# A change to a kernel

A Trainium2 kernel in Tile. Each change is traced through the code before it is run; then its result is given, and at the end why.

## The inputs

From the reference program:

~~~python
kernel_name = 'mk_perceiver_d2_seqx_r4_8e91da'
~~~

The reference program's inputs, by name, type and shape:

~~~text
x: float32 [32, 64, 256]
ctx_1024: float32 [32, 1601, 256]
mask_BxS2_ik0: int32 [32, 1601]
L0_xattn_wq: float32 [256, 256]
L0_xattn_bq: float32 [256]
L0_xattn_wk: float32 [256, 256]
L0_xattn_bk: float32 [256]
L0_xattn_wv: float32 [256, 256]
L0_xattn_bv: float32 [256]
L0_xattn_wo: float32 [256, 256]
L0_xattn_bo: float32 [256]
L0_attn_basis_q: float32 [32, 256]
L0_attn_phase_q: float32 [256, 32]
L0_attn_amp_q: float32 [256, 32]
L0_attn_basis_k: float32 [32, 256]
L0_attn_phase_k: float32 [256, 32]
L0_attn_amp_k: float32 [256, 32]
L0_attn_basis_v: float32 [32, 256]
L0_attn_phase_v: float32 [256, 32]
L0_attn_amp_v: float32 [256, 32]
L0_attn_basis_o: float32 [32, 256]
L0_attn_phase_o: float32 [256, 32]
L0_attn_amp_o: float32 [256, 32]
L0_ffn_Wg: float32 [256, 1]
L0_ffn_Wq: float32 [256, 256]
L0_ffn_Wk: float32 [256, 256]
L0_ffn_Wv: float32 [256, 256]
L0_ffn_Wo: float32 [256, 256]
L1_xattn_q_w: float32 [256, 256]
L1_xattn_q_b: float32 [256]
L1_xattn_k_w: float32 [256, 256]
L1_xattn_k_b: float32 [256]
L1_xattn_v_w: float32 [256, 256]
L1_xattn_v_b: float32 [256]
L1_attn_ln_gamma: float32 [256]
L1_attn_ln_beta: float32 [256]
L1_attn_w_qkv: float32 [256, 3072]
L1_attn_w_out: float32 [1024, 256]
L1_attn_log_temp: float32 [1]
L1_ffn_Wq: float32 [256, 512]
L1_ffn_bq: float32 [512]
L1_ffn_bn_gamma: float32 [64]
L1_ffn_bn_beta: float32 [64]
L1_ffn_sub_key0: float32 [32, 32]
L1_ffn_sub_key1: float32 [32, 32]
L1_ffn_expert_down: float32 [256, 256]
L1_ffn_expert_up: float32 [256, 256]
~~~

## The kernel

This version passes the check below. Parts that the changes do not touch are left out, as marked.

~~~python
import math
from contextlib import ExitStack
import concourse.bass as bass
import concourse.tile as tile
from concourse import bass_isa, mybir
from concourse._compat import with_exitstack
from concourse.masks import make_identity
F32 = mybir.dt.float32
F32R = mybir.dt.float32r
BF16 = mybir.dt.bfloat16
I32 = mybir.dt.int32
AF = mybir.ActivationFunctionType
ALU = mybir.AluOpType
AX = mybir.AxisListType
PSUM = bass.MemoryType.PSUM
DRAM = bass.MemoryType.DRAM
P = 128
NB, NQ, D = 32, 64, 256
NT = NB * NQ // P
NTOK = NB * NQ
NG = NB // 4
NK = 1601
NCH = (NK + P - 1) // P
NKP = NCH * P
NKE = NK + 1
KEYGROUPS = [(0, 3), (3, 3), (6, 3), (9, 2), (11, 2)]
KG = 3 * P
NATGROUPS = [(0, 401), (401, 400), (801, 400), (1201, 400)]
PARTS = (0, 0, 0, 1, 1, 2)
QPARTS = (0, 1, 2, 0, 1, 0)
NH = 32
INNER = 1024
MAGIC = 12582912.0
NEG = -1.0e30
def drain(steps):
    while True:
        try:
            next(steps)
        except StopIteration as end:
            return end.value
class Kernel:
    def __init__(self, ctx, tc, ins, out):
# ... lines 43 to 45 left out
        self.const = ctx.enter_context(tc.tile_pool(name="const", bufs=1))
        self.X = self.const.tile([P, NT, D], F32, tag="X", name="X")
        self.ident = self.const.tile([P, P], F32, tag="ident", name="ident")
        make_identity(nc, self.ident)
        self.identb = self.const.tile([P, P], BF16, tag="identb", name="identb")
        nc.vector.tensor_copy(self.identb, self.ident)
        self.mhalf = self.const.tile([P, 64], F32, tag="mhalf", name="mhalf")
        nc.gpsimd.memset(self.mhalf, -0.5)
        self.sc = ctx.enter_context(tc.tile_pool(name="sa1_sc", bufs=1))
        keep = ctx.enter_context(tc.tile_pool(name="keep", bufs=1, space=DRAM))
        self.hd = keep.tile([P, NT, D], F32, tag="hd", name="hd")
        self.wid = keep.tile([2, P, 3 * INNER], BF16, tag="wid", name="wid")
        self.wod = keep.tile([P, 8, D], BF16, tag="wod", name="wod")
        self.mh = self.const.tile([P, NT], F32, tag="mh", name="mh")
    def evac(self, dst, src):
        self.flip ^= 1
        if self.flip:
            self.nc.scalar.copy(dst, src)
        else:
            self.nc.vector.tensor_copy(dst, src)
    def load_natural(self, dst, src):
        self.nc.sync.dma_start(dst, src.rearrange("(n p) m -> p n m", p=P))
    def load_cols(self, pool, src, n, name):
        t = pool.tile([P, n], F32, tag=name, name=name)
        with self.nc.allow_non_contiguous_dma(reason="a bias, once"):
            self.nc.sync.dma_start(t, src.rearrange("(n p) -> p n", p=P))
        return t
    def load_row(self, pool, src, n, name):
        t = pool.tile([P, n], F32, tag=name, name=name)
        self.nc.sync.dma_start(t, src.unsqueeze(0).to_broadcast([P, n]))
        return t
    def load_weight(self, pool, name):
        w = pool.tile([P, 2, D], F32, tag=name, name=name)
        self.load_natural(w, self.ins[name])
        return w
    def load_weight_T(self, pool, ps, name):
        raw = pool.tile([P, 2, D], F32, tag="wraw", name=f"raw_{name}", bufs=2)
        self.load_natural(raw, self.ins[name])
        w = pool.tile([P, 2, D], F32, tag=name, name=name)
        for ic in range(2):
            tp = ps.tile([P, 512], F32, tag="mm", name=f"tp_{name}_{ic}")
            for oc in range(2):
                self.nc.tensor.transpose(
                    tp[:, oc * P : (oc + 1) * P], raw[:, oc, ic * P : (ic + 1) * P], self.ident
                )
            self.evac(w[:, ic, :], tp[:, :D])
        return w
    def inv_sqrt(self, pool, var, eps, name):
        nc = self.nc
        shape = list(var.shape)
        v = pool.tile(shape, F32, tag="isq_v", name=f"{name}_v")
        y = pool.tile(shape, F32, tag="isq_y", name=f"{name}_y")
        t = pool.tile(shape, F32, tag="isq_t", name=f"{name}_t")
# ... lines 99 to 106 left out
    def norm_stats(self, pool, src, name):
        nc = self.nc
        st = pool.tile([P, NT, 6], F32, tag="ln_st", name=f"{name}_st")
        mv = pool.tile([P, NT, 2], F32, tag="ln_mv", name=f"{name}_mv")
        for t in range(NT):
            nc.vector.bn_stats(st[:, t, :], src[:, t, :])
            nc.vector.bn_aggr(mv[:, t, :], st[:, t, :])
        return mv, self.inv_sqrt(pool, mv[:, :, 1], 1e-5, name)
    def layernorm_T(self, pool, ps, dst, name):
        nc = self.nc
        mv, rstd = self.norm_stats(pool, self.X, name)
        for g in range(4):
            xn = pool.tile([P, 4, D], F32, tag="ln_xn", name=f"{name}_xn{g}", bufs=2)
# ... lines 120 to 125 left out
            for cc in range(2):
                tp = ps.tile([P, 512], F32, tag="mm", name=f"{name}_tp{g}_{cc}")
# ... lines 128 to 132 left out
    def project(self, ps, w, xT, col, n, name):
        t = ps.tile([P, 512], F32, tag="mm", name=name)
        for cc in range(2):
            self.nc.tensor.matmul(
                t[:, :n], w[:, cc, col : col + P], xT[:, cc, :], start=(cc == 0), stop=(cc == 1)
            )
        return t
    def power(self, pool, v, name):
        nc = self.nc
        shape = list(v.shape)
        y = pool.tile(shape, F32, tag="rq_y", name=f"{name}_y")
        t = pool.tile(shape, F32, tag="rq_t", name=f"{name}_t")
        nc.gpsimd.tensor_tensor(y, v, self.mhalf[:, : shape[1]], ALU.pow)
        nc.gpsimd.tensor_tensor(t, y, y, ALU.mult)
        nc.gpsimd.tensor_tensor(t, t, v, ALU.mult)
        nc.gpsimd.tensor_scalar(t, t, -0.5, 1.5, ALU.mult, ALU.add)
        nc.gpsimd.tensor_tensor(y, y, t, ALU.mult)
        return y
    def rsqrt(self, pool, var, eps, name):
        v = pool.tile(list(var.shape), F32, tag="rq_v", name=f"{name}_v")
        self.nc.gpsimd.tensor_scalar(v, var, eps, None, ALU.add)
        return self.power(pool, v, name)
    def split_fp32r(self, pool, src, name, tag):
        nc = self.nc
        hi = pool.tile(list(src.shape), F32R, tag=f"{tag}_hi", name=f"{name}_hi")
        lo = pool.tile(list(src.shape), F32R, tag=f"{tag}_lo", name=f"{name}_lo")
        nc.vector.tensor_copy(hi, src)
        nc.vector.tensor_tensor(lo, src, hi.bitcast(F32), ALU.subtract)
        return hi, lo
    def cosine(self, pool, dst, ph, name, tags):
# ... lines 163 to 167 left out
        n = pool.tile(shape, F32, tag=tags[0], name=f"{name}_n")
        r = pool.tile(shape, F32, tag=tags[1], name=f"{name}_r")
# ... lines 170 to 177 left out
    WNAMES = (
# ... lines 179 to 181 left out
    def load_x(self, t, n):
        xin = self.ins["x"].rearrange("b q d -> (b q) d").rearrange("(t p) d -> p t d", p=P)
        self.nc.sync.dma_start(self.X[:, t : t + n, :], xin[:, t : t + n, :])
    def biases(self, wp, n, which):
        b = self.WNAMES[n][3]
        got = []
        for x in which:
            full = self.ins[b % x if n else b + x]
            if x == "v":
                got.append(self.load_row(wp, full, D, f"b{x}{n}"))
            else:
                got.append(self.load_cols(wp, full, 2, f"b{x}{n}"))
        return got
    def stream_setup(self, wp, bg, bank):
# ... lines 196 to 201 left out
        self.wT = wp.tile([P, D], F32, tag="wT", name="wT")
        self.woT = wp.tile([NH, D], F32, tag="woT", name="woT")
        self.basT = wp.tile([P, 2, P], F32, tag="basT", name="basT")
        ph = bg.tile([P, 2, 4 * NH], F32, tag="kz", name="ph")
        am = bg.tile([P, 2, 4 * NH], F32, tag="pT", name="am")
        bas = bg.tile([P, D], F32, tag="kT", name="bas")
# ... lines 208 to 215 left out
        self.own = wp.tile([P, 8], F32, tag="own", name="own")
# ... lines 217 to 219 left out
        self.blk = wp.tile([P, P], F32, tag="blk", name="blk")
# ... lines 221 to 223 left out
        self.blkb = wp.tile([P, P], BF16, tag="blkb", name="blkb")
        nc.vector.tensor_copy(self.blkb, self.blk)
        yield
        self.eye = wp.tile([P, NQ], F32, tag="eye", name="eye")
        nc.vector.tensor_tensor(self.eye, self.ident[:, :64], self.ident[:, 64:], ALU.add)
        tri = bg.tile([P, P], F32, tag="oT", name="tri")
# ... lines 230 to 234 left out
        self.tri = wp.tile([P, NQ], F32, tag="tri", name="tri64")
# ... lines 236 to 238 left out
        self.v2 = wp.tile([P, 4, 8, 32], F32, tag="v2", name="v2")
        nc.gpsimd.memset(self.v2, 0.0)
        nc.gpsimd.memset(self.v2[:, :, :, 16:17], 1.0)
        w = bg.tile([P, 2, 4 * NH], F32, tag="e", name="w_holo")
# ... lines 243 to 260 left out
        for cc in range(2):
# ... lines 262 to 266 left out
        for c0 in (0, half):
            n = min(half, NK - c0)
            mi = bg.tile([NB, half], I32, tag="kz", name=f"mi{c0}")
# ... lines 270 to 272 left out
            mf = bg.tile([NB, half], BF16, tag="pT", name=f"mf{c0}")
# ... lines 274 to 276 left out
    def temperature(self):
        nc, sc = self.nc, self.sc
        lt = sc.tile([P, 1], F32, tag="lt", name="sa1_lt")
# ... lines 280 to 284 left out
        tr = sc.tile([P, 1], F32, tag="tr", name="sa1_tr")
        tg = sc.tile([P, 1], F32, tag="tg", name="sa1_tg")
# ... lines 287 to 295 left out
    def affine_grids(self, bg):
        nc = self.nc
        self.gb = []
        for i, x in enumerate(("gamma", "beta")):
# ... lines 300 to 305 left out
            m = self.sc.tile([P, 1], F32, tag="gb_m", name=f"sa1_{x}_m")
# ... lines 307 to 309 left out
            t = bg.tile([P, D], F32, tag="sp", name=f"sa1_{x}_t")
# ... lines 311 to 315 left out
    def weight_pieces(self, which):
        if which == "L1_attn_w_qkv":
            return [
                (self.ins[which][i * P : (i + 1) * P, c : c + 256], self.wid[i, :, c : c + 256])
                for i in range(2) for c in range(0, 3 * INNER, 256)
            ]
        return [
            (
                self.ins[which][i * P : (i + 1) * P, :], self.wod[:, i, :]
            )
            for i in range(8)
        ]
    def weight_max(self, bg, which, got):
        nc = self.nc
        for i, (src, _) in enumerate(self.weight_pieces(which)):
            shape = [P] + list(src.shape)[1:]
            w = bg.tile(shape, F32, tag="sp", name=f"{which}_a{i}")
# ... lines 333 to 340 left out
    def weight_grid(self, which, got):
        m = self.all_max(self.sc, got, f"{which}_am")
        yield
        yield
        self.wscale[which] = yield from self.grid_steps(self.sc, m, f"{which}_g")
        yield
    def weight_round(self, bg, which):
        nc = self.nc
        for i, (src, dst) in enumerate(self.weight_pieces(which)):
            shape = [P] + list(src.shape)[1:]
            w = bg.tile(shape, F32, tag="sp", name=f"{which}_b{i}")
# ... lines 352 to 354 left out
            r = bg.tile(shape, BF16, tag="spr", name=f"{which}_r{i}")
# ... lines 356 to 361 left out
    def twice_normed(self, small, bg, t):
        nc = self.nc
        h = bg.tile([P, D], F32, tag="sp", name=f"sa1_h{t}")
        for i, src in enumerate((self.X[:, t, :], h)):
            name = f"sa1_n{i}_{t}"
            st = small.tile([P, 2, 6], F32, tag="st", name=f"{name}_st")
            mv = small.tile([P, 2, 2], F32, tag="mv", name=f"{name}_mv")
# ... lines 369 to 383 left out
    def stream(self):
        nc, tc, ins = self.nc, self.tc, self.ins
        with ExitStack() as ctx:
            def pool(tag, bufs=1, **kw):
                return ctx.enter_context(tc.tile_pool(name=f"st_{tag}", bufs=bufs, **kw))
# ... lines 389 to 405 left out
            self.rows = dram.tile([NB, 3, NKP], BF16, tag="rows", name="rows")
            self.wscale = {}
            acc = ps_a.tile([P, 8, NQ], F32, tag="acc", name="acc")
            nc.vector.memset(acc, 0.0)
            def layer(b):
                return b // NB
            def nrows(b):
                return (96, 98) if layer(b) == 0 else (97, 99)
            banks = [0, 0]
            def bank(name):
                banks[0] += 1
                banks[1] ^= 1
                return ps_m.tile([P, 512], F32, tag=f"mm{banks[1]}", name=name)
            def normed(g, name):
                x = self.X[:, 2 * g : 2 * g + 2, :]
                st = small.tile([P, 2, 6], F32, tag="st", name=f"{name}_st{g}")
                mv = small.tile([P, 2, 2], F32, tag="mv", name=f"{name}_mv{g}")
                for t in range(2):
                    nc.vector.bn_stats(st[:, t, :], x[:, t, :])
                    nc.vector.bn_aggr(mv[:, t, :], st[:, t, :])
                rstd = self.rsqrt(small, mv[:, :, 1], 1e-5, f"{name}_rs{g}")
                yield
                yield
                xn = bg.tile([P, 2, D], F32, tag="xn", name=f"{name}_xn{g}")
                for t in range(2):
                    nc.vector.tensor_scalar(
                        xn[:, t, :], x[:, t, :], mv[:, t, 0:1], rstd[:, t : t + 1],
                        ALU.subtract, ALU.mult,
                    )
                yield
                tp = bank(f"{name}_xt{g}")
                for cc in range(2):
                    for t in range(2):
                        nc.tensor.transpose(
                            tp[:, (2 * cc + t) * P : (2 * cc + t + 1) * P],
                            xn[:, t, cc * P : (cc + 1) * P], self.ident,
                        )
                xT = bg.tile([P, 2, 2 * P], F32, tag="xT", name=f"{name}_xT{g}")
                nc.scalar.copy(xT, tp.rearrange("p (c n) -> p c n", c=2))
                yield
                return xT
            def project(dst, w, xT, name):
                t = bank(name).rearrange("p (c n) -> p c n", c=2)
                for oc in range(2):
                    for cc in range(2):
                        nc.tensor.matmul(
                            t[:, oc, :], w[:, cc, oc * P : (oc + 1) * P], xT[:, cc, :],
                            start=(cc == 0), stop=(cc == 1),
                        )
                return t
            qsts = {}
            def queries(n, g):
# ... lines 458 to 462 left out
                qf = bg.tile([P, 2, 2 * P], F32, tag="qf", name=f"{name}_qf{g}")
# ... lines 464 to 469 left out
                qs = bg.tile([P, 3, 2, 2 * P], BF16, tag="e", name=f"{name}_qs{g}")
# ... lines 471 to 476 left out
                qd = dq.tile([3, D, 2 * P], BF16, tag="qd", name=f"{name}_qd{g}")
# ... lines 478 to 480 left out
                q = kq.tile([P, 16, 2 * P], BF16, tag="qst", name=f"{name}_qst{g}")
# ... lines 482 to 492 left out
            def heads_out(raw, name, f=""):
# ... lines 494 to 499 left out
                rs = small.tile([P, 16], F32, tag="rs", name=f"{name}_rc")
                nc.vector.reciprocal(rs, tp[:, :, 16])
                o = bg.tile([P, 16, 16], F32, tag=f + "o", name=f"{name}_o")
# ... lines 503 to 507 left out
            def flipped(o, name, f=""):
                tp = bank(f"{name}_oT").rearrange("p (c n) -> p c n", n=P)
                for c in range(2):
                    nc.tensor.transpose(tp[:, c, :], o[:, c * P : (c + 1) * P], self.ident)
                oT = bg.tile([P, 2, P], F32, tag=f + "oT", name=f"{name}_oTs")
                nc.scalar.copy(oT, tp[:, :2, :])
                yield
                return oT
            def finish(n, t):
                name = f"xa{n}_{t}"
                raw = bg.tile([P, 8, NQ], F32, tag="fraw", name=f"{name}_raw")
# ... lines 519 to 537 left out
            def attention(g, name, qT, kT, mask, out):
                def own_keys(t, c):
                    kz = bg.tile([P, 2, 8, NQ], F32, tag="kz", name=f"{name}_kz{g}_{t}_{c}")
                    for b in range(2):
                        nc.gpsimd.tensor_tensor(
                            kz[:, b],
                            kT[:, c, (2 * t + b) * NQ : (2 * t + b + 1) * NQ]
                            .unsqueeze(1).to_broadcast([P, 8, NQ]),
                            self.own.unsqueeze(2).to_broadcast([P, 8, NQ]), ALU.mult,
                        )
                        yield
                    return kz
                for t in range(2):
                    e = bg.tile([P, 2, 8, NQ], F32, tag="e", name=f"{name}_e{g}_{t}")
                    kz = yield from own_keys(t, 0)
                    for c in range(2):
# ... lines 554 to 567 left out
                        mx = small.tile([P, 8], F32, tag="mx8", name=f"{name}_mx{g}_{t}_{c}")
# ... lines 569 to 577 left out
                    pT = bg.tile([P, 8, P], F32, tag="pT", name=f"{name}_pT{g}_{t}")
# ... lines 579 to 599 left out
                    raw = bg.tile([P, 8, NQ], F32, tag="kz", name=f"{name}_raw{g}_{t}")
# ... lines 601 to 620 left out
            def self0(g):
# ... lines 622 to 628 left out
                rT = bg.tile([3 * NH, 2 * P], F32, tag="oT", name=f"sa0_rT{g}")
# ... lines 630 to 637 left out
                qT = bg.tile([P, 2, 2 * P], F32, tag="qf", name=f"sa0_qT{g}")
# ... lines 639 to 646 left out
                kT = bg.tile([P, 2, 2 * P], F32, tag="kT", name=f"sa0_kT{g}")
# ... lines 648 to 651 left out
                def out(t, oT):
# ... lines 653 to 658 left out
                    ro = bg.tile([NH, P], F32, tag="ro", name=f"sa0_rs{g}_{t}")
# ... lines 660 to 667 left out
            def ffn0(g):
# ... lines 669 to 676 left out
                def two(tag):
                    return small.tile([P, 2], F32, tag=f"ff_{tag}", name=f"ff0_{tag}{g}")
                def wide(tag, dt=F32):
                    return bg.tile([P, 2, NQ], dt, tag=f"ff_{tag}", name=f"ff0_{tag}{g}")
# ... lines 681 to 726 left out
                qT = bg.tile([P, 2, 2 * P], F32, tag="qf", name=f"ff0_qT{g}")
# ... lines 728 to 730 left out
                kT = bg.tile([P, 2, 2 * P], F32, tag="kT", name=f"ff0_kT{g}")
# ... lines 732 to 736 left out
                def out(t, oT):
                    ao = bank(f"ff0_ao{g}_{t}")
                    for c in range(2):
                        nc.tensor.matmul(
                            ao[:, :D], oT[:, c, :], self.wff[3][:, c, :],
                            start=(c == 0), stop=(c == 1),
                        )
                    x = self.X[:, 2 * g + t, :]
                    nc.vector.scalar_tensor_tensor(
                        x, ao[:, :D], gsel[:, t : t + 1], x, ALU.mult, ALU.add
                    )
                    yield
                yield from attention(g, "ff0", qT, kT, mask, out)
            def load(b, g):
                c0, n = KEYGROUPS[g]
                raw = inp.tile([P, 2, KG], F32, tag="raw", name=f"raw{b}_{g}")
                nc.sync.dma_start(
                    raw[:, :, : n * P],
                    ins["ctx_1024"][b % NB, :, c0 * P : (c0 + n) * P].rearrange(
                        "(c p) n -> p c n", p=P
                    ),
                )
                return raw
            def split(b, g, raw):
                n = KEYGROUPS[g][1] * P
                hi = inp.tile([P, 2, KG], F32R, tag="chi", name=f"chi{b}_{g}")
                lo = inp.tile([P, 2, KG], F32R, tag="clo", name=f"clo{b}_{g}")
                nc.vector.tensor_copy(hi[:, :, :n], raw[:, :, :n])
                nc.gpsimd.tensor_tensor(
                    lo[:, :, :n], raw[:, :, :n], hi[:, :, :n].bitcast(F32), ALU.subtract
                )
                return hi, lo
            kds, vs, ksts = {}, {}, {}
            seq = [(b, g) for b in range(2 * NB) for g in range(len(KEYGROUPS))]
            def weight(n, x):
                raw = inp.tile([P, 2, D], F32, tag="raw", name=f"wraw{n}_{x}")
                self.load_natural(raw, ins[self.WNAMES[n][x]])
                return raw
            def cut(raw, n, x):
                return self.split_fp32r(wp, raw, f"w{n}_{x}", f"w{x}")
            def projections():
# ... lines 778 to 782 left out
                for i, (b, g) in enumerate(seq):
# ... lines 784 to 793 left out
                    if g == 0:
                        kds[b] = dkv.tile([3, D, NKP], BF16, tag="kd", name=f"kd{b}")
                        vs[b] = []
                    v = vp_.tile(
# ... lines 798 to 806 left out
                    ks = work.tile([P, 3, 2, KG], BF16, tag="ks", name=f"ks{b}_{g}")
                    r = work.tile([P, 2, KG], F32, tag="kr", name=f"kr{b}_{g}", bufs=1)
# ... lines 809 to 854 left out
            PER_BATCH = sum(
                12 * max(min(n * P, NKE - c0 * P), P) + 6 * D * n for c0, n in KEYGROUPS
            )
            def fetch(u):
                b, q4 = divmod(u, 4)
                first, NA = (1, 98) if layer(b) == 0 else (0, 99)
                k = kp_.tile([P, 4, NKE], BF16, tag="kst", name=f"kst{u}")
# ... lines 862 to 873 left out
            def tokens(u):
                b, q4 = divmod(u, 4)
                return qsts[b // 4], 4 * q4, slice((b % 4) * NQ, (b % 4 + 1) * NQ)
            def maxima(u):
                q, h0, tok = tokens(u)
                k = ksts[u]
                NR, NA = nrows(u // 4)
                mx = small.tile([P, 2, 4], F32, tag="mx", name=f"mx{u}")
                mm = small.tile([P, 2, 3], BF16, tag="mm", name=f"mm{u}")
                nc.gpsimd.memset(mm[:, :, 0:1], 1.0)
                for p in range(2):
                    for g, (k0, n) in enumerate(NATGROUPS):
                        sp = ps_n.tile([P, 512], F32, tag="sp", name=f"sp{u}_{p}_{g}")
# ... lines 887 to 893 left out
                neg = small.tile([P, 2], F32, tag="neg", name=f"neg{u}")
# ... lines 895 to 898 left out
                rp = ps_t.tile([P, 512], F32, tag="tp", name=f"rp{u}")
# ... lines 900 to 909 left out
            def probabilities(u, i):
                q, h0, tok = tokens(u)
                k = ksts[u]
                NA = nrows(u // 4)[1]
                two = min(2, NCH - 2 * i)
                m = min(P, NK - 2 * i * P)
                sp = ps_t.tile([P, 2, 4, NQ], F32, tag="tp", name=f"tp{u}_{i}")
# ... lines 917 to 923 left out
                e = pt.tile([P, 2, 4, NQ], F32, tag="e", name=f"e{u}_{i}")
                nc.scalar.activation(e[:m, :two], sp[:m, :two], AF.Exp)
                return e
            def weighted(u, i, e):
                b, q4 = divmod(u, 4)
                slot = 2 * q4 + b % 2
                v = vs[b]
                for c in range(2 * i, min(2 * i + 2, NCH)):
                    m = min(P, NK - c * P)
                    for h in range(4):
                        nc.tensor.matmul(
                            acc[32 * h : 32 * h + 17, slot, :], v[c][:m, 4 * q4 + h, :],
                            e[:m, c - 2 * i, h, :], start=(c == 0), stop=(c == NCH - 1),
                        )
            NU = 2 * NB * 4
            proj = projections()
            made = [0]
            def keys_values(target, slack=0.0):
                while made[0] < target * PER_BATCH and (
                    banks[0] < 2 or made[0] < (target - slack) * PER_BATCH
                ):
                    got = next(proj, None)
                    if got is None:
                        return
                    made[0] += got
            ends, spare, groups, current = [], [], [], []
            def prepare():
                yield from self.affine_grids(bg)
                for which, n in (("L1_attn_w_qkv", 24), ("L1_attn_w_out", 8)):
                    got = self.sc.tile([P, n], F32, tag=f"wm{n}", name=f"{which}_m")
                    yield from self.weight_max(bg, which, got)
                    yield from self.weight_grid(which, got)
                    yield from self.weight_round(bg, which)
                yield from self.temperature()
# ... lines 958 to 970 left out
            def group_step():
                while current or groups:
                    if not current:
                        groups.sort(key=lambda x: x[0])
                        current.append(groups.pop(0)[1])
                    if next(current[0], True) is None:
                        return
                    current.pop()
# ... lines 979 to 981 left out
            self.wq = wp.tile([P, 2, D], F32, tag="wq", name="wq")
            self.load_natural(self.wq, ins[self.WNAMES[0][0]])
            self.bq, self.bk, self.bv = self.biases(wp, 0, "q"), self.biases(wp, 0, "k"), []
            ones = bg.tile([NB, NKP], BF16, tag="e", name="ones")
# ... lines 986 to 998 left out
            LEAD = 1.5
# ... lines 1000 to 1041 left out
    def all_max(self, pool, cols, name):
        nc = self.nc
        part = pool.tile([P, 1], F32, tag="am_part", name=f"{name}_part")
        got = pool.tile([P, 1], F32, tag=name, name=name)
        nc.vector.tensor_reduce(part, cols, AX.X, ALU.max)
        nc.gpsimd.partition_all_reduce(got, part, P, bass_isa.ReduceOp.max)
        return got
    def grid_steps(self, pool, m, name):
        nc = self.nc
        m2 = pool.tile([P, 1], F32, tag="gr_m", name=f"{name}_m")
        f = pool.tile([P, 1], F32, tag="gr_f", name=f"{name}_f")
        c = pool.tile([P, 1], F32, tag="gr_c", name=f"{name}_c")
        s = pool.tile([P, 1], F32, tag=f"{name}_s", name=f"{name}_s")
        inv = pool.tile([P, 1], F32, tag=f"{name}_i", name=f"{name}_i")
# ... lines 1056 to 1060 left out
        for _ in range(3):
# ... lines 1062 to 1066 left out
    def grid(self, pool, m, name):
        return drain(self.grid_steps(pool, m, name))
    def times(self, pool, a, b, name):
        t = pool.tile([P, 1], F32, tag=name, name=name)
        self.nc.vector.tensor_tensor(t, a, b, ALU.mult)
        return t
    def below(self, pool, k, name):
        c = pool.tile([P, 1], F32, tag=name, name=name)
        self.nc.vector.tensor_scalar(c, k, 1.0, 0.5, ALU.min, ALU.mult)
        self.nc.vector.tensor_scalar(c, c, -0.5, None, ALU.add)
        return c
    def exact_exp(self, pool, x, name):
        nc = self.nc
        n = pool.tile([P, 1], F32, tag="ex_n", name=f"{name}_n")
        r = pool.tile([P, 1], F32, tag="ex_r", name=f"{name}_r")
        p = pool.tile([P, 1], F32, tag="ex_p", name=f"{name}_p")
        e = pool.tile([P, 1], I32, tag="ex_e", name=f"{name}_e")
# ... lines 1084 to 1098 left out
    def l1_self(self, one, qk):
        nc, tc, sc = self.nc, self.tc, self.sc
        temp = self.temp
        with ExitStack() as ctx:
            keep = ctx.enter_context(tc.tile_pool(name="sa1_keep", bufs=1))
            small = ctx.enter_context(tc.tile_pool(name="sa1_small", bufs=2))
            psum = ctx.enter_context(tc.tile_pool(name="sa1_ps", bufs=1, space=PSUM))
            wout = keep.tile([P, 8, D], BF16, tag="wout", name="sa1_wout")
            v2 = keep.tile([P, NB, 512], BF16, tag="v2", name="sa1_v2")
            rz = keep.tile([P, NT, 2, 8], F32, tag="rz", name="sa1_rz")
            negb = keep.tile([P, P], BF16, tag="negb", name="sa1_negb")
            hw = ctx.enter_context(ExitStack())
            hwp = hw.enter_context(tc.tile_pool(name="sa1_hw", bufs=1, side="right"))
            hT = hwp.tile([P, 2, NTOK], BF16, tag="hT", name="sa1_hT")
            wi = hwp.tile([P, 2, 3 * INNER], BF16, tag="wi", name="sa1_wi")
            first = hw.enter_context(ExitStack())
            h_pool = first.enter_context(tc.tile_pool(name="sa1_h", bufs=1))
            ctx.enter_context(tc.manual_schedule())
            turns = {}
            def two(name, tags=(0, 1, 2, 3)):
                turns[tags] = turns.get(tags, -1) + 1
                tag = tags[turns[tags] % len(tags)]
                return psum.tile([P, 1024], F32, tag=f"ps{tag}", name=name)
            def whole(name, shape, dt=F32):
                return fl.tile(shape, dt, tag=name.split("@")[0], name=f"sa1_{name}")
            h = h_pool.tile([P, NT, D], F32, tag="h", name="sa1_h")
# ... lines 1125 to 1131 left out
            fl = first.enter_context(tc.tile_pool(name="sa1_hf", bufs=2))
# ... lines 1133 to 1155 left out
            fl = hw.enter_context(tc.tile_pool(name="sa1_fl", bufs=3, side="right"))
# ... lines 1157 to 1184 left out
            mx = sc.tile([P, 48], F32, tag="mxq", name="sa1_mxq")
# ... lines 1186 to 1199 left out
            c1 = self.below(sc, k1, "sa1_c1")
            def scaled(n, x, k, c, share):
                t = whole(f"fi@s{n}", list(x.shape))
                if n % share == share - 1:
                    nc.vector.tensor_scalar(t, x, k, c, ALU.mult, ALU.add)
                else:
                    nc.scalar.activation(t, x, AF.Identity, bias=c, scale=k)
                return t
            def floored(t, dst):
                nc.vector.tensor_scalar(dst, t, MAGIC, MAGIC, ALU.add, ALU.subtract)
# ... lines 1210 to 1218 left out
            fl = ctx.enter_context(tc.tile_pool(name="sa1_fl2", bufs=3))
            def e(t):
                return qk[:, t].rearrange("p s a n -> p (s a n)").bitcast(F32)
            def dots(t, name, tags=(0, 1, 2, 3)):
                d = two(name, tags).rearrange("p (j a k) -> p j a k", j=2, k=NQ)
                for p in range(8):
                    for b2 in range(2):
                        n = slice(b2 * NQ, (b2 + 1) * NQ)
                        for j in range(2):
                            r = slice(64 * j, 64 * j + 64)
                            nc.tensor.matmul(
                                d[n, j, p, :], qk[r, t, 0, p, n], qk[r, t, 1, p, n],
                                start=True, stop=True,
                            )
                return d.rearrange("p j a k -> p (j a) k")
            mx = sc.tile([P, NT], F32, tag="mxd", name="sa1_mxd")
# ... lines 1235 to 1246 left out
            for t in range(NT + 2):
                if t + 1 < NT:
                    held[t + 1] = dots(t + 1, f"sa1_dq{t + 1}", (0, 1))
                if t < NT:
# ... lines 1251 to 1254 left out
                    top = small.tile([P, 16], F32, tag="top", name=f"sa1_top{t}")
                    tr = small.tile([P, 16], F32, tag="tr", name=f"sa1_topr{t}")
                    tb = small.tile([P, 16], F32, tag="tb", name=f"sa1_topb{t}")
                    tn = small.tile([P, 16], BF16, tag="tn", name=f"sa1_topn{t}")
# ... lines 1259 to 1297 left out
            mx = sc.tile([P, NT], F32, tag="mxo", name="sa1_mxo")
# ... lines 1299 to 1357 left out
            mf = sc.tile([P, NT // 4], F32, tag="mxf", name="sa1_mxf")
# ... lines 1359 to 1390 left out
            for g in range(4):
                y = whole(f"{'y' if g < 3 else 'fi'}@f{g}", [P, 4, D])
                for i in (slice(0, 2), slice(2, 4)) if g == 0 else (slice(0, 4),):
                    nc.scalar.activation(y[:, i], fps[g][:, i], AF.Identity, scale=k4)
                ys.append(y)
            def add(t, n):
                r = whole(f"r@f{t}", [P, 4, D], BF16)[:, :n, :]
                b = whole(f"b@f{t}", [P, 4, D], BF16)[:, :n, :]
                y = ys[t // 4][:, t % 4 : t % 4 + n, :]
                nc.vector.tensor_scalar(r, y, MAGIC, MAGIC, ALU.add, ALU.subtract)
                nc.vector.tensor_tensor(b, y, r, ALU.is_lt)
                nc.vector.tensor_tensor(r, r, b, ALU.subtract)
                x = self.X[:, t : t + n, :]
                nc.vector.scalar_tensor_tensor(x, r, s_f, x, ALU.mult, ALU.add)
            return self.pk_front(ctx, qk, add, two)
    NE, NKEY, PAD = 256, 32, 36
    SENT, HIT = -1.0e30, 1.0e30
    def pk_setup(self, one, psum):
        nc, ins, NKEY = self.nc, self.ins, self.NKEY
        def tile(name, shape):
            return one.tile(shape, F32, tag=name, name=f"pk_{name}")
# ... lines 1412 to 1414 left out
        self.wqx = tile("wqx", [P, 2, 512])
        self.dT = tile("dT", [P, 2, D])
        self.swap = tile("swap", [P, P])
        self.gam, self.bet = tile("gam", [P, 1]), tile("bet", [P, 1])
# ... lines 1419 to 1426 left out
        for i in range(2):
            h = slice(64 * i, 64 * i + 64)
            nc.sync.dma_start(self.gam[h], ins["L1_ffn_bn_gamma"].unsqueeze(1))
            nc.sync.dma_start(self.bet[h], ins["L1_ffn_bn_beta"].unsqueeze(1))
        self.load_natural(self.up, ins["L1_ffn_expert_up"])
        yield
# ... lines 1433 to 1459 left out
        for ic in range(2):
            for oc in range(2):
# ... lines 1462 to 1464 left out
                )
        nc.scalar.copy(self.dT, tp[:, :512].rearrange("p (c e) -> p c e", c=2))
        yield
    def pk_product(self, gp, hT, G, g, ec):
        nc = self.nc
        for cc in range(2):
            nc.tensor.matmul(
                gp, self.dT[:, cc, ec * P : (ec + 1) * P],
                hT[:, cc, g * 512 : (g + 1) * 512], start=(cc == 0), stop=(cc == 1),
            )
        nc.scalar.activation(G[:, ec, g * 512 : (g + 1) * 512], gp, AF.Gelu)
    def pk_front(self, ctx, qk, add, two):
        nc, tc = self.nc, self.tc
        small = ctx.enter_context(tc.tile_pool(name="pk_fs", bufs=2))
        work = ctx.enter_context(tc.tile_pool(name="pk_fw", bufs=2))
        flat = qk.rearrange("p t s a n -> p (t s a n)").bitcast(F32)
        hT = flat[:, : 2 * NTOK].rearrange("p (c n) -> p c n", c=2)
        qT = flat[:, 2 * NTOK : 6 * NTOK].rearrange("p (c n) -> p c n", c=4)
        G = flat[:, 6 * NTOK :].rearrange("p (c n) -> p c n", c=2)
        st = small.tile([P, 4, 4, 6], F32, tag="st", name="pk_st")
        def banks(name):
            return two(name).rearrange("p (i n) -> p i n", i=2)
        def normed(t, n):
            st = small.tile([P, 4, 6], F32, tag="lst", name=f"pk_lst{t}")
            mv = small.tile([P, 4, 2], F32, tag="lmv", name=f"pk_lmv{t}")
            for i in range(n):
                nc.vector.bn_stats(st[:, i, :], self.X[:, t + i, :])
                nc.vector.bn_aggr(mv[:, i, :], st[:, i, :])
            rstd = self.rsqrt(small, mv[:, :n, 1], 1e-5, f"pk_ln{t}")
            xn = work.tile([P, 4, D], F32, tag="xn", name=f"pk_xn{t}")
            if t == 0:
                for i in range(n):
                    nc.vector.tensor_scalar(
                        xn[:, i, :], self.X[:, t + i, :], mv[:, i, 0:1], rstd[:, i : i + 1],
                        ALU.subtract, ALU.mult,
                    )
                return xn
            off = small.tile([P, 4], F32, tag="off", name=f"pk_off{t}")
            nc.gpsimd.tensor_tensor(off[:, :n], mv[:, :n, 0], rstd, ALU.mult)
            nc.gpsimd.tensor_scalar(off[:, :n], off[:, :n], -1.0, None, ALU.mult)
            for i in range(n):
                nc.scalar.activation(
                    xn[:, i, :], self.X[:, t + i, :], AF.Identity,
                    bias=off[:, i : i + 1], scale=rstd[:, i : i + 1],
                )
            return xn
        def flipped(t, n, xn):
            tp = banks(f"pk_xt{t}")
            for cc in range(2):
                for i in range(n):
                    nc.tensor.transpose(
                        tp[:, cc, i * P : (i + 1) * P], xn[:, i, cc * P : (cc + 1) * P],
                        self.ident,
                    )
            nc.scalar.copy(hT[:, :, t * P : (t + n) * P], tp[:, :, : n * P])
        def queries(t, n, c2):
            sl = slice(t * P, (t + n) * P)
            q = banks(f"pk_q{t}_{c2}")
            for i in range(2):
                c = 2 * c2 + i
                for cc in range(2):
                    nc.tensor.matmul(
                        q[:, i, : n * P], self.wqx[:, cc, c * P : (c + 1) * P], hT[:, cc, sl],
                        start=(cc == 0), stop=(cc == 1),
                    )
                nc.scalar.activation(
                    qT[:, c, sl], q[:, i, : n * P], AF.Identity, bias=self.bqx[:, c : c + 1]
                )
        def query_stats(g):
            for c in range(4):
                nc.vector.bn_stats(st[:, c, g, :], qT[:, c, g * 512 : (g + 1) * 512])
        def products(g):
            gp = banks(f"pk_gp{g}")
            for ec in range(2):
                self.pk_product(gp[:, ec, :], hT, G, g, ec)
# ... lines 1540 to 1542 left out
        flipped(0, 2, xns[0])
        xns.append(normed(2, 2))
        add(4, 4)
        queries(0, 2, 0)
# ... lines 1547 to 1551 left out
        for g in range(4):
# ... lines 1553 to 1558 left out
            if g:
                queries(4 * g, 4, 1)
            else:
                queries(2, 2, 1)
            if g == 0:
                add(12, 4)
            query_stats(g)
        mv = small.tile([P, 8, 2], F32, tag="mv", name="pk_mv")
        for c in range(4):
            nc.vector.bn_aggr(mv[:, c, :], st[:, c].rearrange("p a b -> p (a b)"))
        def one(name):
            return small.tile([P, 1], F32, tag=name, name=f"pk_{name}")
# ... lines 1571 to 1574 left out
        products(0)
        nc.vector.tensor_copy(mv[:, 4:, :].rearrange("p c i -> p (c i)"), mp[:, :8])
        less, var, y, t = one("less"), one("var"), one("bn_y"), one("bn_t")
        dm = small.tile([P, 8], F32, tag="dm", name="pk_dm")
# ... lines 1579 to 1584 left out
        nc.vector.tensor_scalar(var, var, 0.125, 1e-5, ALU.mult, ALU.add)
        nc.gpsimd.tensor_tensor(y, var, self.mhalf[:, :1], ALU.pow)
        nc.vector.tensor_scalar(t, y, y, var, ALU.mult, ALU.mult)
        nc.vector.tensor_scalar(t, t, -0.5, 1.5, ALU.mult, ALU.add)
# ... lines 1589 to 1591 left out
        )
        return hT, qT, G
    def l1_ffn(self, hT, qT, G):
        nc, tc = self.nc, self.tc
        NE, NKEY, PAD, SENT, HIT = self.NE, self.NKEY, self.PAD, self.SENT, self.HIT
        with ExitStack() as ctx:
            big = ctx.enter_context(tc.tile_pool(name="pk_big", bufs=1))
            small = ctx.enter_context(tc.tile_pool(name="pk_small", bufs=2))
            work = ctx.enter_context(tc.tile_pool(name="pk_w", bufs=2))
            psum = ctx.enter_context(tc.tile_pool(name="pk_ps", bufs=2, space=PSUM))
            ctx.enter_context(tc.manual_schedule())
            n2 = big.tile([P, NT, 16], F32, tag="n2", name="pk_n2")
            ss = [big.tile([P, 16, PAD], F32, tag=f"s{i}", name=f"pk_s{i}") for i in range(3)]
            for s in ss:
                nc.gpsimd.memset(s[:, :, NKEY:], SENT)
            def bank(name, tag):
                return psum.tile([P, 512], F32, tag=tag, name=name, bufs=1 + (tag != "e"))
            def length(g, c):
                if c == 0:
                    nps[g] = psum.tile([P, 4, 4, 4], F32, tag="a", name=f"pk_np{g}", bufs=1)
                q = qT[:, c, g * 512 : (g + 1) * 512]
                q2 = work.tile([P, 512], F32, tag="q2", name=f"pk_q2{g}_{c}")
                nc.scalar.activation(q2, q, AF.Square, bias=self.shift, scale=self.scl)
                if g == 0:
                    nc.vector.tensor_scalar(q, q, self.scl, self.shift, ALU.mult, ALU.add)
                else:
                    nc.scalar.activation(q, q, AF.Identity, bias=self.shift, scale=self.scl)
                for i in range(4):
                    nc.tensor.matmul(
                        nps[g][:, i, c, :], q2[:, i * P : (i + 1) * P], self.grp,
                        start=True, stop=True,
                    )
            def rooted(g):
                v = n2[:, 4 * g : 4 * g + 4, :].rearrange("p t g -> p (t g)")
                nc.scalar.activation(v, nps.pop(g).rearrange("p i c g -> p (i c g)"), AF.Sqrt)
            def inverted(g):
                v = n2[:, 4 * g : 4 * g + 4, :].rearrange("p t g -> p (t g)")
                nc.vector.tensor_scalar(v, v, 1e-12, None, ALU.max)
                nc.vector.reciprocal(v, v)
            def scores(t):
                sp = bank(f"pk_sp{t}", "b")
                for c in range(4):
                    nc.tensor.matmul(
                        sp[:, c * P : (c + 1) * P], qT[:, c, t * P : (t + 1) * P], self.kbd,
                        start=True, stop=True,
                    )
                raw = work.tile([P, 16, NKEY], F32, tag="sraw", name=f"pk_sraw{t}")
                nc.scalar.copy(raw.rearrange("p g k -> p (g k)"), sp)
                raws[t] = raw
            def scaled(t):
                nc.gpsimd.tensor_tensor(
                    ss[t % 3][:, :, :NKEY], raws.pop(t),
                    n2[:, t, :].unsqueeze(2).to_broadcast([P, 16, NKEY]), ALU.mult,
                )
            def raised(t):
                w = work.tile([P, 16, NKEY], F32, tag="w", name=f"pk_wt{t}", bufs=3)
                nc.scalar.activation(w, ss[t % 3][:, :, :NKEY], AF.Exp)
                return w
            def chosen(t, w):
                s = ss[t % 3]
                m8 = work.tile([P, 16, 8], F32, tag="m8", name=f"pk_m8{t}")
                for g in range(16):
                    nc.vector.max(m8[:, g, :], s[:, g, :NKEY])
                nc.vector.memset(m8[:, :, 4:], SENT)
                hit = work.tile([P, 16, PAD], F32, tag="hit", name=f"pk_hit{t}")
                for g in range(16):
                    nc.vector.match_replace(hit[:, g, :], m8[:, g, :], s[:, g, :], HIT)
                later(t)
                nc.vector.scalar_tensor_tensor(
                    w, hit[:, :, :NKEY], HIT, w, ALU.is_equal, ALU.mult
                )
                z = work.tile([P, 8, 2], F32, tag="z", name=f"pk_z{t}")
                nc.vector.tensor_reduce(z.rearrange("p h s -> p (h s)"), w, AX.X, ALU.add)
                nc.vector.reciprocal(z, z)
                w4 = w.rearrange("p (h s) k -> p h s k", s=2)
                past = work.tile([P, 8], F32, tag="past", name=f"pk_past{t}")
                nc.vector.tensor_reduce(past, w4[:, :, 0, 8:], AX.X, ALU.add)
                w0 = work.tile([P, 8, 8], F32, tag="w0", name=f"pk_w0{t}")
                zz = work.tile([P, 8], F32, tag="zz", name=f"pk_zz{t}")
                nc.vector.tensor_tensor(zz, z[:, :, 0], z[:, :, 1], ALU.mult)
                nc.vector.tensor_tensor(past, past, z[:, :, 0], ALU.mult)
                nc.vector.tensor_tensor(
                    w0, w4[:, :, 0, :8], zz.unsqueeze(2).to_broadcast([P, 8, 8]), ALU.mult
                )
                rest = work.tile([P, 1], F32, tag="rest", name=f"pk_rest{t}")
                nc.vector.tensor_reduce(rest, past, AX.X, ALU.add)
                pr = work.tile([P, 8, 8, NKEY], F32, tag="pr", name=f"pk_pr{t}")
                for h in range(8):
                    eng = nc.vector if t == NT - 1 and h % 2 else nc.gpsimd
                    eng.tensor_tensor(
                        pr[:, h], w0[:, h, :].unsqueeze(2).to_broadcast([P, 8, NKEY]),
                        w4[:, h, 1, :].unsqueeze(1).to_broadcast([P, 8, NKEY]), ALU.mult,
                    )
                last = pr[:, 0, 7, NKEY - 1 :]
                nc.gpsimd.tensor_tensor(last, last, rest, ALU.add)
                return pr
            outv = self.out.rearrange("b q d -> (b q) d").rearrange("(t p) d -> t p d", p=P)
            def summed(t):
                wps[t] = bank(f"pk_we{t}", "c")
                prf = prs.pop(t).rearrange("p h i k -> p h (i k)")
                for ec in range(2):
                    for h in range(8):
                        nc.tensor.matmul(
                            wps[t][:, ec * P : (ec + 1) * P], prf[:, h, ec * P : (ec + 1) * P],
                            self.ident, start=(h == 0), stop=(h == 7),
                        )
            def weighted(t):
                aT = work.tile([P, 2, P], F32, tag="aT", name=f"pk_aT{t}")
                nc.vector.tensor_tensor(
                    aT, wps.pop(t)[:, :D].rearrange("p (c n) -> p c n", c=2),
                    G[:, :, t * P : (t + 1) * P], ALU.mult,
                )
                aTs[t] = aT
            def applied(t):
                aT = aTs.pop(t)
                ops[t] = bank(f"pk_op{t}", "d")
                for ec in range(2):
                    nc.tensor.matmul(
                        ops[t][:, :D], aT[:, ec, :], self.up[:, ec, :],
                        start=(ec == 0), stop=(ec == 1),
                    )
            def finished(t):
                y = work.tile([P, D], F32, tag="y", name=f"pk_y{t}")
                nc.vector.tensor_tensor(y, ops.pop(t)[:, :D], self.X[:, t, :], ALU.add)
                nc.sync.dma_start(outv[t], y)
            def later(t):
                if 0 <= t - 3:
                    finished(t - 3)
                if 0 <= t - 2 < NT:
                    weighted(t - 2)
            raws, nps, ws, prs, wps, aTs, ops = {}, {}, {}, {}, {}, {}, {}
            for c in range(4):
                length(0, c)
            rooted(0)
            inverted(0)
            def raise_(t):
                ws[t] = raised(t)
            for t in range(-2, NT + 3):
                g, c = divmod(t + 6, 4)
                steps = [lambda: length(g, c)] if g < 4 else []
                if t + 2 < NT:
                    steps.append(lambda: scores(t + 2))
                if 0 <= t + 1 < NT:
                    steps.append(lambda: raise_(t + 1))
                for step in reversed(steps) if t < 0 else steps:
                    step()
                if -1 <= t <= 4:
                    i = t + 3
                    self.pk_product(bank(f"pk_gp{i}", "e"), hT, G, i // 2, i % 2)
                if g < 4 and c == 3:
                    rooted(g)
                if t != 0 and t + 2 < NT:
                    scaled(t + 2)
                if 0 <= t < NT:
                    prs[t] = chosen(t, ws.pop(t))
                    if g < 4 and c == 3:
                        inverted(g)
                elif t >= NT:
                    later(t)
                if t == 0:
                    scaled(2)
                if 1 <= t <= NT:
                    summed(t - 1)
                if 2 <= t <= NT + 1:
                    applied(t - 2)
    def run(self):
        self.stream()
        with self.tc.tile_pool(name="pk_one", bufs=1) as one:
            held = one.tile([P, NT, 2, 8, P], BF16, tag="qk", name="sa1_qk")
            self.l1_ffn(*self.l1_self(one, held))
@with_exitstack
def kernel_body(ctx: ExitStack, tc: tile.TileContext, ins: dict, out: bass.AP):
    Kernel(ctx, tc, ins, out).run()
def kernel(**inputs):
# ... lines 1766 to 1770 left out
    for name, value in inputs.items():
# ... lines 1772 to 1778 left out
        ins[name] = nc.dram_tensor(
            f"in_{name}_dram", a.shape, mybir.dt.from_np(a.dtype), kind="ExternalInput"
        ).ap()
    out = nc.dram_tensor("out_0_dram", (NB, NQ, D), F32, kind="ExternalOutput").ap()
# ... lines 1783 to 1787 left out
~~~

## The check

Each version is built for the chip and then run in the instruction-level simulator with its race detector on. The run must end, and the outputs must be finite and agree with the reference within bounds. A version can fail by a data race, a semaphore race, a deadlock, NaN or inf, wrong values, a read of memory that it has not written, or a refusal by the build. The simulator fills memory that was never written with NaN and refuses most reads of bytes that still belong to an earlier tile. Tile gives a tile its slot at its first write; tiles of one tag take their slots in the order in which the code first writes them, while other ready work may be reordered; a deadlock over slots is found when the kernel is built. The race detector takes semaphore waits and drains, with what follows from them, as order. Queue order serves between TensorE's matmuls and transposes, except in the row-tile case below; on another engine it does not order a compute instruction's write after an earlier compute instruction's read, whatever the distance. It also counts as data races, when nothing orders them, two engines on one PSUM bank and 32-partition quadrant, reads included; two matmuls from different row tiles of one tiling mode into one bank and quadrant; and two Pool instructions in which different Q7 cores both read or both write the same 16 partitions, the cores being counted from each operand's start partition. A wait on an engine's compute instruction covers its earlier compute instructions. Most reads of SBUF or PSUM bytes last written under another tensor's name are refused, padding included.

## Change 1, to the kernel above

~~~diff
--- before.py
+++ after.py
@@ -1465,14 +1465,16 @@
                 )
         nc.scalar.copy(self.dT, tp[:, :512].rearrange("p (c e) -> p c e", c=2))
         yield
-    def pk_product(self, gp, hT, G, g, ec):
+    def pk_products(self, gp, hT, G, g, ecs):
         nc = self.nc
-        for cc in range(2):
-            nc.tensor.matmul(
-                gp, self.dT[:, cc, ec * P : (ec + 1) * P],
-                hT[:, cc, g * 512 : (g + 1) * 512], start=(cc == 0), stop=(cc == 1),
-            )
-        nc.scalar.activation(G[:, ec, g * 512 : (g + 1) * 512], gp, AF.Gelu)
+        sl = slice(g * 512, (g + 1) * 512)
+        for i, ec in enumerate(ecs):
+            for cc in range(2):
+                nc.tensor.matmul(
+                    gp[:, i, :], self.dT[:, cc, ec * P : (ec + 1) * P], hT[:, cc, sl],
+                    start=(cc == 0), stop=(cc == 1),
+                )
+        nc.scalar.activation(G[:, ecs[0] : ecs[-1] + 1, sl], gp, AF.Gelu)
     def pk_front(self, ctx, qk, add, two):
         nc, tc = self.nc, self.tc
         small = ctx.enter_context(tc.tile_pool(name="pk_fs", bufs=2))
@@ -1533,10 +1535,6 @@
         def query_stats(g):
             for c in range(4):
                 nc.vector.bn_stats(st[:, c, g, :], qT[:, c, g * 512 : (g + 1) * 512])
-        def products(g):
-            gp = banks(f"pk_gp{g}")
-            for ec in range(2):
-                self.pk_product(gp[:, ec, :], hT, G, g, ec)
         add(0, 2)
         xns = [normed(0, 2)]
         add(2, 2)
@@ -1572,7 +1570,7 @@
         nc.tensor.matmul(
             mp[:, :8], self.swap, mv[:, :4, :].rearrange("p c i -> p (c i)"), start=True, stop=True
         )
-        products(0)
+        self.pk_products(banks("pk_gp0"), hT, G, 0, (0, 1))
         nc.vector.tensor_copy(mv[:, 4:, :].rearrange("p c i -> p (c i)"), mp[:, :8])
         less, var, y, t = one("less"), one("var"), one("bn_y"), one("bn_t")
         dm = small.tile([P, 8], F32, tag="dm", name="pk_dm")
@@ -1602,6 +1600,7 @@
             ctx.enter_context(tc.manual_schedule())
             n2 = big.tile([P, NT, 16], F32, tag="n2", name="pk_n2")
             ss = [big.tile([P, 16, PAD], F32, tag=f"s{i}", name=f"pk_s{i}") for i in range(3)]
+            nc.vector.memset(n2[:, 0, :1], 1.0)
             for s in ss:
                 nc.gpsimd.memset(s[:, :, NKEY:], SENT)
             def bank(name, tag):
@@ -1610,7 +1609,7 @@
                 if c == 0:
                     nps[g] = psum.tile([P, 4, 4, 4], F32, tag="a", name=f"pk_np{g}", bufs=1)
                 q = qT[:, c, g * 512 : (g + 1) * 512]
-                q2 = work.tile([P, 512], F32, tag="q2", name=f"pk_q2{g}_{c}")
+                q2 = work.tile([P, 512], F32, tag="q2", name=f"pk_q2{g}_{c}", bufs=4)
                 nc.scalar.activation(q2, q, AF.Square, bias=self.shift, scale=self.scl)
                 if g == 0:
                     nc.vector.tensor_scalar(q, q, self.scl, self.shift, ALU.mult, ALU.add)
@@ -1715,37 +1714,45 @@
                 nc.vector.tensor_tensor(y, ops.pop(t)[:, :D], self.X[:, t, :], ALU.add)
                 nc.sync.dma_start(outv[t], y)
             def later(t):
+                if t % 4 == 2 and t < NT - 2:
+                    inverted(t // 4 + 1)
+                if 0 < t < NT - 2:
+                    scaled(t + 2)
                 if 0 <= t - 3:
                     finished(t - 3)
                 if 0 <= t - 2 < NT:
                     weighted(t - 2)
             raws, nps, ws, prs, wps, aTs, ops = {}, {}, {}, {}, {}, {}, {}
+            def raise_(t):
+                ws[t] = raised(t)
+            def loaded(f):
+                x = small.tile([P, 1], F32, tag="none", name="pk_none")
+                nc.scalar.activation(x, n2[:, 0, :1], f)
+            loaded(AF.Sqrt)
             for c in range(4):
                 length(0, c)
             rooted(0)
+            loaded(AF.Exp)
             inverted(0)
-            def raise_(t):
-                ws[t] = raised(t)
             for t in range(-2, NT + 3):
                 g, c = divmod(t + 6, 4)
-                steps = [lambda: length(g, c)] if g < 4 else []
-                if t + 2 < NT:
-                    steps.append(lambda: scores(t + 2))
                 if 0 <= t + 1 < NT:
-                    steps.append(lambda: raise_(t + 1))
-                for step in reversed(steps) if t < 0 else steps:
-                    step()
+                    raise_(t + 1)
+                if t < 0:
+                    scores(t + 2)
+                if g < 4:
+                    length(g, c)
+                if 0 <= t < NT - 2:
+                    scores(t + 2)
                 if -1 <= t <= 4:
                     i = t + 3
-                    self.pk_product(bank(f"pk_gp{i}", "e"), hT, G, i // 2, i % 2)
+                    self.pk_products(bank(f"pk_gp{i}", "e").unsqueeze(1), hT, G, i // 2, (i % 2,))
                 if g < 4 and c == 3:
                     rooted(g)
-                if t != 0 and t + 2 < NT:
+                if t < 0:
                     scaled(t + 2)
                 if 0 <= t < NT:
                     prs[t] = chosen(t, ws.pop(t))
-                    if g < 4 and c == 3:
-                        inverted(g)
                 elif t >= NT:
                     later(t)
                 if t == 0:
~~~

### Trace

1. The diff, hunk by hunk.
 - `pk_product` becomes `pk_products(gp, hT, G, g, ecs)`: one Gelu ACTIVATE over all of `ecs`. It touches PSUM `gp` (now indexed `gp[:, i, :]`) and `G`.
 - The local `products` in `pk_front` is removed, and its call becomes `self.pk_products(banks("pk_gp0"), hT, G, 0, (0, 1))`.
 - `nc.vector.memset(n2[:, 0, :1], 1.0)` is added in `l1_ffn`.
 - `q2` gets `bufs=4`.
 - `later(t)` gains `inverted(t // 4 + 1)` and `scaled(t + 2)`, each under a condition.
 - `loaded(f)` is added with tile tag `none`, called with Sqrt and with Exp.
 - The loop order is rewritten: `raise_`, then `scores` or `length`; `scaled` stays in the loop only for t < 0 and for t == 0; `inverted` leaves the loop.

2. Shapes of `pk_products` in the front. `banks` returns `two(name).rearrange("p (i n) -> p i n", i=2)`, which is [128, 2, 512] fp32, two banks. Each `gp[:, i, :]` is 512 fp32, exactly one bank, so each matmul stays inside its bank, with `start=(cc == 0)` opening a separate bank for each `i`. The ACTIVATE reads [128, 2, 512] and writes `G[:, 0:2, 0:512]`, also [128, 2, 512]. Is one read across two PSUM banks legal? The Trainium skill, in the advanced engine details, says trn2 allows reading multiple banks with one instruction. The same form stands in `flipped`: `nc.scalar.copy(hT[...], tp[:, :, : n * P])` with n = 4. The operand has 1024 elements, under ScalarE's 4K PSUM limit.

3. Shapes in `l1_ffn`. `bank(...,"e").unsqueeze(1)` turns [128, 512] into [128, 1, 512]; `self.own.unsqueeze(2)` shows that a tile takes this method. With `ecs = (i % 2,)`, `gp[:, 0, :]` is [128, 512], and `G[:, e : e + 1, sl]` is [128, 1, 512], matching `gp`. For t = -1..4, i = 2..7, giving (g, ec) = (1,0), (1,1), (2,0), (2,1), (3,0), (3,1). Group 0 comes from the front. Every part of `G` is written once. Does any caller keep the old name? Both printed calls are changed. `pk_front` is partly left out, and unseen lines are not guessed at; no further product is needed, since groups 1 to 3 are made here.

4. When is `G` read? `weighted(t - 2)` runs in `later(t)`. Token tile 4 (group 1) is read at t = 6, after i = 3 at t = 0. Tile 12 (group 3) is read at t = 14, after i = 7 at t = 4. The values arrive in time.

5. The loop, first trips. Before it: `length(0, 0..3)`, `rooted(0)`, `loaded(Exp)`, `inverted(0)`.
 - t = -2: g, c = 1, 0. `scores(0)`, `length(1,0)`, `scaled(0)` into ss[0].
 - t = -1: `raise_(0)` reads ss[0], already scaled. Then `scores(1)`, `length(1,1)`, product 2, `scaled(1)` into ss[1].
 - t = 0: `raise_(1)` reads ss[1]; `length(1,2)`; `scores(2)`; product 3; `chosen(0)`; then `scaled(2)` into ss[2]. `later(0)` adds nothing, because both conditions are false.
 - t = 1: `raise_(2)` reads ss[2]; `length(1,3)`; `scores(3)`; `rooted(1)`; `chosen(1)`, whose `later(1)` runs `scaled(3)` into ss[0].
 - t = 2: `raise_(3)` reads ss[0]; `length(2,0)`; `scores(4)`; `chosen(2)` with `inverted(1)` then `scaled(4)`.

6. Is `inverted` run exactly once for each group, after its root and before its first use? `rooted(g)` falls at t = 4g - 3: 1, 5, 9. `later` inverts at t = 2, 6, 10, with `t // 4 + 1` = 1, 2, 3. The guard `t < NT - 2` is t < 14, which excludes 14, where the index would be 4. First uses are `scaled(4)`, `scaled(8)`, `scaled(12)` in `later(2)`, `later(6)`, `later(10)`, each directly after the inversion in the same call. Had `scaled` been written above `inverted`, the raw norm would have multiplied the scores; it is written below.

7. Coverage of `scaled`: t = -2, -1 give 0, 1; t = 0 gives 2; `0 < t < 14` gives 3..15. `scores`: 0, 1 for t < 0, then 2..15. So `raws.pop` meets each key once, after its `scores`. For t = 16, 17, 18, `later` fails both guards, so nothing is popped twice.

8. Does the later `scaled` damage a score tile in use? `scaled(t + 2)` writes ss[(t + 2) % 3] = ss[(t - 1) % 3]. At t = 5 that is ss[1], whose readers were `raised(4)` and `chosen(4)`, both traced in earlier trips. `chosen(5)` reads ss[2], and `raise_(6)` read ss[0]. These writes fall on GpSimd after ScalarE and VectorE reads, and Tile puts the semaphores on those dependencies. Only columns `:NKEY` are written, so the SENT padding stays under the same tensor name.

9. `length` and `scores` order. `scores(4)` at t = 2 needs `length(1, 0..3)`, done at t = -2..1. `scores(8)` at t = 6 needs group 2, at t = 2..5. `scores(12)` at t = 10 needs group 3, at t = 6..9. The one `a` buffer: `length(2,0)` opens it at t = 2, after `rooted(1)` read it at t = 1.

10. Could manual order plus slots deadlock? `w` has 3 buffers: `raise_(t + 1)` takes the slot of w(t - 2), last read by the products and reductions of `chosen(t - 2)`, two trips earlier. `sraw` has 2: `scores(t + 2)` takes raw(t)'s slot, freed by `scaled(t)` at t - 2. `e` has one bank, and each Gelu precedes the next product. `q2` tiles are read by matmuls of the same `length` call. `c`: `summed(t - 1)` needs the slot of t - 3, freed by `weighted(t - 3)` in `later(t - 1)`. Every release stands earlier in program order than the write waiting for it.

11. `loaded`. The first call reads n2[:, 0, 0], written as 1.0 by the VectorE memset. The second reads it after `rooted(0)` wrote n2[:, 0:4, :], a ScalarE-to-ScalarE dependency through SBUF that Tile tracks. Can Exp overflow there? The value is the norm of 32 batch-normalised components, a few units for ordinary gains, far below 88. The result goes to `x`, which nobody reads. `inverted(0)` then overwrites n2 in place on VectorE, a tracked write after a read. Tag `none` has two slots in `small`, one per call. The shared name `pk_none` is only a label; neither tile is read, so no read can meet bytes under another name.

12. Space. `q2` grows by 2 × 2048 = 4096 B per partition. The large visible parts here are `qk` 65536, X 16384, `pr` 16384 and `w` 6144, with the rest of this phase a few tens of KiB, since the pools of `l1_self` have closed. The sum is far below about 208 KiB. PSUM stays a 1, b 2, c 2, d 2, e 1: eight banks.

13. Weighing. Arithmetic is unchanged; only order and instruction grouping move. The riskiest new access is `scaled(4)` reading n2 group 1 in `later(2)`, closed by `inverted(t // 4 + 1)` above it and `rooted(1)` at t = 1. What remains open is small: builder behaviour towards the unread `pk_none` tiles. The forecast is that the version passes.

Verdict before the run: it passes the check (chance of passing: 90 in 100).

### Result

The version passed the check.

## Why change 1 passed

A near version produced NaN or inf:

~~~text
NonfiniteError: dt.float32@pk_s1_71814_set:[[576, 128], [36, 16], [1, 32]]_acted has 458 nonfinite elements, 0.6988525390625%
~~~

From that version to this one:

~~~diff
--- before.py
+++ after.py
@@ -1601,4 +1601,5 @@
             n2 = big.tile([P, NT, 16], F32, tag="n2", name="pk_n2")
             ss = [big.tile([P, 16, PAD], F32, tag=f"s{i}", name=f"pk_s{i}") for i in range(3)]
+            nc.vector.memset(n2[:, 0, :1], 1.0)
             for s in ss:
                 nc.gpsimd.memset(s[:, :, NKEY:], SENT)
@@ -1716,4 +1717,6 @@
                 if t % 4 == 2 and t < NT - 2:
                     inverted(t // 4 + 1)
+                if 0 < t < NT - 2:
+                    scaled(t + 2)
                 if 0 <= t - 3:
                     finished(t - 3)
@@ -1725,9 +1728,10 @@
             def loaded(f):
                 x = small.tile([P, 1], F32, tag="none", name="pk_none")
-                nc.scalar.activation(x, self.mhalf[:, :1], f)
-            loaded(AF.Square)
+                nc.scalar.activation(x, n2[:, 0, :1], f)
+            loaded(AF.Sqrt)
             for c in range(4):
                 length(0, c)
             rooted(0)
+            loaded(AF.Exp)
             inverted(0)
             for t in range(-2, NT + 3):
@@ -1746,5 +1750,5 @@
                 if g < 4 and c == 3:
                     rooted(g)
-                if t != 0 and t + 2 < NT:
+                if t < 0:
                     scaled(t + 2)
                 if 0 <= t < NT:
~~~

The most fragile place is the reciprocal of the norms. `rooted(1)` at t = 1 leaves plain norms in `n2` for token tiles 4 to 7, and `inverted(1)` runs only in `later(2)`, called from inside `chosen(2)`. The first user is `scaled(4)`. In this version it stands in the same `later(2)`, one statement below `inverted(t // 4 + 1)`, so it multiplies by the reciprocal; tiles 8 and 12 repeat this in `later(6)` and `later(10)`.

The near version had the inversion in `later` too, but ran `scaled(t + 2)` from the loop under `if t != 0 and t + 2 < NT:`, before `chosen(t, ws.pop(t))`. At t = 2 `scaled(4)` therefore multiplied the scores by the norm itself. Tile 4 goes to `ss[4 % 3]`, that is `pk_s1`, and `raised(4)` takes Exp of it. The message names that view: 128 × 16 × 32 = 65536 elements with row step 36 (`PAD`), of which 458, or 0.69885 %, were nonfinite after the activation. Overflow of Exp is the likely form; the message gives only the count.

The deciding rule comes from the code: program order decides which value of `n2` a later operation reads, and the dependency tracking keeps that order, right or wrong.

On a chip. No chip run of this version is shown, and a pass in the simulator leaves that open.

The trace in hindsight. Step 6 decided it: it placed the roots at t = 1, 5, 9, the inversions at 2, 6, 10, and said that with `scaled` above `inverted` "the raw norm would have multiplied the scores", which is the near version's fault. Step 11's "a few units for ordinary gains" is a guess, since the setup lines of `grp`, `scl` and `shift` are left out; the clean run settles that Exp stayed finite there. The pass also settles, for the simulator, step 13's doubt over the unread `pk_none` tiles and step 2's one Gelu over two banks.

To carry over. When a step that turns a buffer in place from norm to reciprocal is moved into a helper called later in the trip, check for the first tile of every group that its consumer is written after that call, since tracked dependencies preserve a wrong program order just as faithfully.
